# A change to a kernel

A Trainium2 kernel in Tile for eight cores. Each change is traced through the code before it is run; then its result is given, and at the end why.

## The inputs

From the reference program:

~~~python
kernel_name = 'mk_flamingo_gated_d1_seqx_r8_f839dc'
~~~

The reference program's inputs, by name, type and shape, before any split over the cores:

~~~text
x: bfloat16 [128, 64, 128]
ctx_1024: bfloat16 [128, 64, 128]
g_xattn: bfloat16 [1]
g_ffn: bfloat16 [1]
L0_xattn_Wq: bfloat16 [128, 128]
L0_xattn_bq: bfloat16 [128]
L0_xattn_Wk: bfloat16 [128, 128]
L0_xattn_bk: bfloat16 [128]
L0_xattn_Wv: bfloat16 [128, 128]
L0_xattn_bv: bfloat16 [128]
L0_xattn_Wo: bfloat16 [128, 128]
L0_xattn_bo: bfloat16 [128]
L0_ffn_gate_w: bfloat16 [8, 128]
L0_ffn_gate_b: bfloat16 [8]
L0_ffn_w0: bfloat16 [8, 256, 128]
L0_ffn_b0: bfloat16 [8, 256]
L0_ffn_w1: bfloat16 [8, 256, 128]
L0_ffn_b1: bfloat16 [8, 256]
L0_ffn_w2: bfloat16 [8, 128, 256]
L0_ffn_b2: bfloat16 [8, 128]
~~~

## The kernel

This version passes the check below.

~~~python
import numpy as np
import ml_dtypes
from contextlib import ExitStack
from concourse import mybir
F32 = mybir.dt.float32
F32R = mybir.dt.float32r
F16 = mybir.dt.float16
BF = mybir.dt.bfloat16
I32 = mybir.dt.int32
U32 = mybir.dt.uint32
ACT = mybir.ActivationFunctionType
ALU = mybir.AluOpType
AX = mybir.AxisListType
ENG = mybir.EngineType
NPBF = ml_dtypes.bfloat16
SCALE = 8.0 ** -0.5
SHIFT = 9.0
S_MAX = 19.8
N2_MAX = (S_MAX / SCALE) ** 2
def input_shard_spec():
    a = ("core_a", "core_b", "hbm")
    return {"x": (a, None, None), "ctx_1024": (a, None, None)}
def _consts():
    f = np.arange(128)
    d = f % 8
    inv = 1.0 / 10000.0 ** (np.arange(0, 8, 2, dtype=np.float64) / 8)
    th = inv[d % 4]
    sgn = np.where(d < 4, -1.0, 1.0)
    s = np.arange(64)
    cosk = np.cos(th[:, None] * s[None, :])
    sink = sgn[:, None] * np.sin(th[:, None] * s[None, :])
    mask = ((f[:, None] % 32) // 8 == np.arange(4)[None, :]).astype(np.float32)
    iota = np.tile(np.arange(8, dtype=np.float32), (128, 1))
    f32c = np.concatenate([cosk, sink, mask, iota], axis=1).astype(np.float32)
    ident = np.eye(128, dtype=np.float32)
    blk = (f[:, None] // 8 == np.arange(16)[None, :]).astype(np.float32)
    b16c = np.concatenate([ident, blk], axis=1)
    esel = np.zeros((8, 8, 128), np.float32)
    for e in range(8):
        esel[e, e, :] = 1.0
    return f32c, b16c.astype(NPBF), esel.reshape(8, 1024).astype(np.float16)
def kernel(tc, ins, outs):
    nc = tc.nc
    f32c, b16c, eselc = _consts()
    d_f32c = nc.inline_tensor(f32c, name="c_f32")
    d_b16c = nc.inline_tensor(b16c, name="c_b16")
    d_esel = nc.inline_tensor(eselc, name="c_esel")
    out = outs[0]
    with ExitStack() as st:
        cst = st.enter_context(tc.sbuf_pool(name="cst", bufs=1))
        wk0 = st.enter_context(tc.sbuf_pool(name="wk", bufs=2))
        gd0 = st.enter_context(tc.sbuf_pool(name="gd", bufs=2))
        class _Cur:
            pool = wk0
            def tile(self, *a, **k):
                return self.pool.tile(*a, **k)
        wk = _Cur()
        pp = st.enter_context(tc.psum_pool(name="pp", bufs=2))
        st.enter_context(tc.manual_schedule(engines={ENG.PE, ENG.Activation, ENG.DVE, ENG.Pool, ENG.SP}))
        V, A, P_, T_ = nc.vector, nc.scalar, nc.gpsimd, nc.tensor
        def big(name):
            return pp.tile([128, 2, 512], F32, name=name, tag="big", bufs=2)
        def mt(name, shape=(128, 512), dt=F32):
            return pp.tile(list(shape), dt, name=name, tag="m", bufs=4)
        def flat(t):
            return t[:].rearrange("p a b -> p (a b)")
        xd = ins["x"][:].rearrange("b s d -> (b s) d").rearrange("(h p j) d -> h p (j d)", h=2, p=128)
        x_sb = [cst.tile([128, 4, 128], BF, name=f"x{h}") for h in range(2)]
        wn = cst.tile([128, 4, 128], BF, name="wn")
        cb = cst.tile([128, 144], BF, name="cb")
        cf = cst.tile([128, 140], F32, name="cf")
        ctxT = cst.tile([128, 1024], BF, name="ctxT")
        brow = cst.tile([1, 4, 128], BF, name="brow")
        gs = cst.tile([128, 2], BF, name="gs")
        w0T = cst.tile([128, 2048], BF, name="w0T")
        w1T = cst.tile([128, 2048], BF, name="w1T")
        w2T = cst.tile([128, 2, 1024], BF, name="w2T")
        gw = cst.tile([8, 129], BF, name="gw")
        b2 = cst.tile([8, 128], BF, name="b2")
        esel = cst.tile([8, 8, 128], F16, name="esel")
        nc.sync.dma_start(out=flat(x_sb[0]), in_=xd[0])
        A.dma_start(out=cb[:], in_=d_b16c[:])
        nc.sync.dma_start_transpose(out=ctxT[:].unsqueeze(1), in_=ins["ctx_1024"][:].rearrange("b s d -> (b s) d"))
        A.dma_start(out=wn[:, 1], in_=ins["L0_xattn_Wk"][:])
        A.dma_start(out=wn[:, 0], in_=ins["L0_xattn_Wq"][:])
        nc.sync.dma_start(out=cf[:], in_=d_f32c[:])
        for i, n in enumerate(("bq", "bk", "bv", "bo")):
            (P_ if i < 2 else nc.sync).dma_start(out=brow[:, i], in_=ins["L0_xattn_" + n][:].unsqueeze(0))
        P_.dma_start(out=gs[:, 0:1], in_=ins["g_xattn"][:].unsqueeze(0).to_broadcast([128, 1]))
        nc.sync.dma_start(out=flat(x_sb[1]), in_=xd[1])
        nc.sync.dma_start(out=wn[:, 2], in_=ins["L0_xattn_Wv"][:])
        nc.sync.dma_start(out=wn[:, 3], in_=ins["L0_xattn_Wo"][:])
        nc.sync.dma_start_transpose(out=w1T[:].unsqueeze(1), in_=ins["L0_ffn_w1"][:].rearrange("e h d -> (e h) d"))
        nc.sync.dma_start_transpose(out=w0T[:].unsqueeze(1), in_=ins["L0_ffn_w0"][:].rearrange("e h d -> (e h) d"))
        wB = [cst.tile([128, 2048], BF, name=f"wB{i}") for i in range(2)]
        wrow = nc.dram_tensor("wrow", [2, 2048], BF)
        nc.sync.dma_start(out=wrow[1:2, :], in_=w1T[0:1, :])
        nc.sync.dma_start_transpose(out=w2T[:], in_=ins["L0_ffn_w2"][:].rearrange("e d h -> (e d) h"))
        nc.sync.dma_start(out=wrow[0:1, :], in_=w0T[0:1, :])
        nc.sync.dma_start(out=wB[1][:], in_=wrow[1:2, :].to_broadcast([128, 2048]))
        nc.sync.dma_start(out=wB[0][:], in_=wrow[0:1, :].to_broadcast([128, 2048]))
        P_.dma_start(out=gs[:, 1:2], in_=ins["g_ffn"][:].unsqueeze(0).to_broadcast([128, 1]))
        nc.sync.dma_start(out=gw[:, :128], in_=ins["L0_ffn_gate_w"][:])
        nc.sync.dma_start(out=gw[:, 128:129], in_=ins["L0_ffn_gate_b"][:].unsqueeze(1))
        nc.sync.dma_start(out=b2[:], in_=ins["L0_ffn_b2"][:])
        nc.sync.dma_start(out=esel[:].rearrange("p a b -> p (a b)"), in_=d_esel[:])
        cosk, sink = cf[:, 0:64], cf[:, 64:128]
        maskc = cf[:, 128:132]
        iota8 = cf[:, 132:140].unsqueeze(1).to_broadcast([128, 4, 8])
        idb = cb[:, 0:128]
        blk = cb[:, 128:144]
        nhalf = cst.tile([128, 4], F32, name="nhalf")
        P_.memset(nhalf[:], -0.5)
        orow = cst.tile([1, 128], BF, name="orow")
        P_.memset(orow[:], 1.0)
        vbr = [cst.tile([128, 4, 8, 2, 17], F16, name=f"vbr{h}") for h in range(2)]
        zrow = cst.tile([1, 512], BF, name="zrow")
        ones2 = cst.tile([128, 128], F32, name="ones2")
        woq = cst.tile([128, 4, 128], BF, name="woq")
        cq = cst.tile([128, 2, 4, 8, 16], F32, name="cq")
        idh = cst.tile([128, 128], F16, name="idh")
        idf = cst.tile([128, 128], F32, name="idf")
        tg = cst.tile([128, 2], F32, name="tg")
        htg = cst.tile([128, 2], F32, name="htg")
        shift = cst.tile([128, 1], F32, name="shift")
        V.memset(shift[:], -SHIFT)
        warm = cst.tile([128, 1], F32, name="warm")
        A.activation(out=warm[:], in_=shift[:], func=ACT.Tanh)
        def pool_prep0():
            for h in range(2):
                P_.memset(vbr[h][:].rearrange("p a b c d -> p (a b c d)"), 0.0)
                for c in range(2):
                    P_.memset(vbr[h][64 * c:64 * c + 64, :, :, c, 16].rearrange("p a b -> p (a b)"), 1.0)
            P_.memset(ones2[:], 1.0)
        def pool_prep2():
            P_.memset(woq[:].rearrange("p a b -> p (a b)"), 0.0)
            P_.memset(zrow[:], 0.0)
            P_.tensor_copy(out=idf[:], in_=idb)
        def pool_woq():
            for c in range(2):
                for hp in range(2):
                    dst = woq[:, c * 2 + hp].rearrange("p (i c d) -> p i c d", c=2, d=8)[:, :, c]
                    src = wn[:, 3].rearrange("p (i u d) -> p i u d", u=2, d=8)[:, :, hp]
                    P_.tensor_copy(out=dst, in_=src)
        wT = cst.tile([128, 4, 128], BF, name="wT")
        wrT = cst.tile([128, 2, 128], BF, name="wrT")
        woz = cst.tile([128, 4, 128], BF, name="woz")
        bias = cst.tile([128, 4], F32, name="bias")
        bob = cst.tile([128, 128], F32, name="bob")
        xb = [cst.tile([128, 4, 128], F32, name=f"xb{h}") for h in range(2)]
        bvc = cst.tile([128, 1], BF, name="bvc")
        gT = cst.tile([128, 8], F32, name="gT")
        ghl = cst.tile([128, 16], F16, name="ghl")
        w0p = cst.tile([128, 2048], F16, name="w0p")
        w1p = cst.tile([128, 2048], F16, name="w1p")
        def swap(dst, src, pre):
            s_ = src.rearrange(f"p {pre}(h t r) -> p {pre}h t r", t=2, r=4)
            d_ = dst.rearrange(f"p {pre}(h t r) -> p {pre}h t r", t=2, r=4)
            return [(d_[..., 0, :], s_[..., 1, :]), (d_[..., 1, :], s_[..., 0, :])]
        def wprep():
            wps = mt("wps", (128, 4, 128), BF)
            for i in range(2):
                T_.transpose(wps[:, i], wn[:, i], idb)
            A.activation(out=wT[:, 0:2], in_=wps[:, 0:2], func=ACT.Copy)
            for t in range(2):
                s_ = wps[:, 0:2].rearrange("p a (h t r) -> p (a h) t r", t=2, r=4)
                d_ = wrT[:].rearrange("p a (h t r) -> p (a h) t r", t=2, r=4)
                V.tensor_copy(out=d_[:, :, t], in_=s_[:, :, 1 - t])
        def bprep():
            br = cst.tile([1, 2, 128], BF, name="br")
            for t in range(2):
                s_ = brow[:, 0:2].rearrange("p a (h t r) -> p (a h) t r", t=2, r=4)
                d_ = br[:].rearrange("p a (h t r) -> p (a h) t r", t=2, r=4)
                V.tensor_copy(out=d_[:, :, t], in_=s_[:, :, 1 - t])
            H[0]["br"] = br
        def bprep2():
            br = H[0]["br"]
            bps = mt("bps", (128, 5))
            for i in range(2):
                T_.matmul(bps[:, i:i + 1], lhsT=brow[:, i], rhs=orow[:, 0:1], start=True, stop=True)
                T_.matmul(bps[:, 2 + i:3 + i], lhsT=br[:, i], rhs=orow[:, 0:1], start=True, stop=True)
            T_.matmul(bps[:, 4:5], lhsT=brow[:, 2], rhs=orow[:, 0:1], start=True, stop=True)
            V.tensor_copy(out=bias[:], in_=bps[:, 0:4])
            V.tensor_copy(out=bvc[:], in_=bps[:, 4:5])
        def wvprep():
            wps = mt("wpsv", (128, 128), BF)
            T_.transpose(wps[:], wn[:, 2], idb)
            A.activation(out=wT[:, 2], in_=wps[:], func=ACT.Copy)
        def woprep():
            wps = mt("wpso", (128, 5, 128), BF)
            for i in range(4):
                T_.transpose(wps[:, i], woq[:, i], idb)
            T_.transpose(wps[:, 4], wn[:, 3], idb)
            A.activation(out=flat(woz), in_=wps[:, 0:4].rearrange("p a b -> p (a b)"), func=ACT.Copy)
            A.activation(out=wT[:, 3], in_=wps[:, 4], func=ACT.Copy)
            bop = mt("bop", (128, 128))
            T_.matmul(bop[:], lhsT=orow[:], rhs=brow[:, 3], start=True, stop=False)
            T_.matmul(bop[:], lhsT=bvc[:].to_broadcast([128, 128]), rhs=wT[:, 3], start=False, stop=True)
            A.activation(out=bob[:], in_=bop[:], func=ACT.Copy, scale=tg[:, 0:1])
        def xbias(h):
                P_.tensor_tensor(out=xb[h][:], in0=x_sb[h][:], in1=bob[:].unsqueeze(1).to_broadcast([128, 4, 128]), op=ALU.add)
        def gprep():
            gf = cst.tile([8, 128], F32, name="gf")
            gwl = cst.tile([8, 1], F32, name="gwl")
            V.tensor_copy(out=gwl[:], in_=gw[:, 0:1])
            V.tensor_scalar(out=gf[:, 1:128], in0=gw[:, 1:128], scalar1=gwl[:], scalar2=None, op0=ALU.subtract)
            V.tensor_copy(out=gf[:, 0:1], in_=gw[:, 128:129])
            gps = mt("gps", (128, 8))
            T_.transpose(gps[:], gf[:], idf[0:8, 0:8])
            V.tensor_copy(out=gT[:], in_=gps[:])
            V.tensor_copy(out=ghl[:, 0:8], in_=gT[:])
            V.tensor_tensor(out=ghl[:, 8:16], in0=gT[:], in1=ghl[:, 0:8], op=ALU.subtract)
            A.activation(out=tg[:, 1:2], in_=gs[:, 1:2], func=ACT.Tanh)
            V.tensor_scalar(out=htg[:, 0:1], in0=tg[:, 1:2], scalar1=0.5, scalar2=None, op0=ALU.mult)
            V.tensor_scalar(out=htg[:, 1:2], in0=tg[:, 1:2], scalar1=-0.5, scalar2=None, op0=ALU.mult)
        def fold(i):
            src_, dst_ = (w0T, w1T)[i], (w0p, w1p)[i]
            for k in range(2):
                sl = slice(1024 * k, 1024 * k + 1024)
                P_.tensor_tensor(out=dst_[:, sl], in0=src_[:, sl], in1=wB[i][:, sl], op=ALU.subtract)
        def fold_b(i):
            P_.dma_start(out=(w0p, w1p)[i][0:1, :], in_=ins[("L0_ffn_b0", "L0_ffn_b1")[i]][:].rearrange("e h -> (e h)").unsqueeze(0))
        def ln_stats(src, name):
            stt = wk.tile([128, 4, 6], F32, name="stt" + name)
            mv = wk.tile([128, 4, 2], F32, name="mv" + name)
            for j in range(4):
                V.bn_stats(out=stt[:, j], in_=src[:, j])
            for j in range(4):
                V.bn_aggr(out=mv[:, j], in_=stt[:, j])
            ve = wk.tile([128, 4], F32, name="ve" + name)
            rs = wk.tile([128, 4], F32, name="rs" + name)
            V.tensor_scalar(out=ve[:], in0=mv[:, :, 1], scalar1=1e-5, scalar2=None, op0=ALU.add)
            P_.tensor_tensor(out=rs[:], in0=ve[:], in1=nhalf[:], op=ALU.pow)
            return mv, rs
        def ln_apply(st_, src, dst, engs):
            mv, rs = st_
            nm = wk.tile([128, 4], F32, name="nm")
            V.scalar_tensor_tensor(out=nm[:], in0=mv[:, :, 0], scalar=-1.0, in1=rs[:], op0=ALU.mult, op1=ALU.mult)
            for j in range(4):
                e_ = engs[j]
                if e_ is A:
                    A.activation(out=dst[:, j], in_=src[:, j], func=ACT.Identity, scale=rs[:, j:j + 1], bias=nm[:, j:j + 1])
                else:
                    e_.tensor_scalar(out=dst[:, j], in0=src[:, j], scalar1=rs[:, j:j + 1], scalar2=nm[:, j:j + 1], op0=ALU.mult, op1=ALU.add)
        H = [dict(), dict()]
        def ln_a(h):
            H[h]["lna"] = ln_stats(x_sb[h], "a")
        def ln_a2(h, engs):
            H[h]["xn"] = wk.tile([128, 4, 128], F16, name="xn")
            ln_apply(H[h]["lna"], x_sb[h], H[h]["xn"], engs)
        def xt_a(h):
            xps = mt("xps", (128, 4, 128), F16)
            for j in range(4):
                T_.transpose(xps[:, j], H[h]["xn"][:, j], idh[:])
            H[h]["xnT"] = wk.tile([128, 512], F16, name="xnT")
            A.activation(out=H[h]["xnT"][:], in_=flat(xps), func=ACT.Copy)
        def proj(h, i):
            rhs = H[h]["xnT"][:] if i == 0 else ctxT[:, 512 * h:512 * h + 512]
            pa, pb = mt("pa"), mt("pb")
            T_.matmul(pa[:], lhsT=wT[:, i], rhs=rhs, start=True, stop=True)
            T_.matmul(pb[:], lhsT=wrT[:, i], rhs=rhs, start=True, stop=True)
            H[h]["pab", i] = (pa, pb)
            if i == 0:
                sq = wk.tile([128, 512], BF, name="sqq")
                A.activation(out=sq[:], in_=pa[:], func=ACT.Square, bias=bias[:, 0:1])
                H[h]["sqq"] = sq
        def rope(h, i):
            pa, pb = H[h]["pab", i]
            t1 = wk.tile([128, 512], F16, name="t1")
            t2 = wk.tile([128, 512], F16, name="t2")
            if i == 0:
                v = lambda a: a
                ct, sn = [cq[:, t].rearrange("p j b u -> p (j b u)") for t in range(2)]
            else:
                v = lambda a: a.rearrange("p (b s) -> p b s", s=64)
                ct, sn = [t.unsqueeze(1).to_broadcast([128, 8, 64]) for t in (cosk, sink)]
            V.scalar_tensor_tensor(out=v(t1[:]), in0=v(pa[:]), scalar=bias[:, i:i + 1], in1=ct, op0=ALU.add, op1=ALU.mult)
            V.scalar_tensor_tensor(out=v(t2[:]), in0=v(pb[:]), scalar=bias[:, 2 + i:3 + i], in1=sn, op0=ALU.add, op1=ALU.mult)
            r = wk.tile([128, 512], F16, name="rqk"[0:1] + "qk"[i])
            V.tensor_tensor(out=r[:], in0=t1[:], in1=t2[:], op=ALU.add)
            if i == 1:
                km = wk.tile([128, 8], F32, name="km")
                kh = wk.tile([128, 8], F16, name="kh")
                V.tensor_reduce(out=km[:], in_=v(r[:]), axis=AX.X, op=ALU.add)
                P_.tensor_scalar(out=kh[:], in0=km[:], scalar1=1.0 / 64, scalar2=0.0, op0=ALU.mult, op1=ALU.add)
                rc = wk.tile([128, 512], F16, name="rc")
                P_.tensor_tensor(out=v(rc[:]), in0=v(r[:]), in1=kh[:].unsqueeze(2).to_broadcast([128, 8, 64]), op=ALU.subtract)
                r = rc
            H[h]["qk"[i]] = r
        def masks(h):
            q = H[h]["q"]
            qbd = wk.tile([128, 4, 512], F16, name="qbd")
            for j in range(4):
                if j == 3:
                    A.activation(out=qbd[:, j], in_=q[:], func=ACT.Copy, scale=maskc[:, j:j + 1])
                else:
                    V.tensor_scalar(out=qbd[:, j], in0=q[:], scalar1=maskc[:, j:j + 1], scalar2=None, op0=ALU.mult)
            H[h]["qbd"] = qbd
        def kguard(h):
            sq = wk.tile([128, 512], BF, name="sqk")
            A.activation(out=sq[:], in_=H[h]["k"][:], func=ACT.Square)
            nk = mt("nk", (16, 512))
            T_.matmul(nk[:], lhsT=blk, rhs=sq[:], start=True, stop=True)
            H[h]["nk"] = wk.tile([16, 8], F32, name="nkm")
            V.tensor_reduce(out=H[h]["nk"][:], in_=nk[:].rearrange("p (b s) -> p b s", s=64), axis=AX.X, op=ALU.max)
        def masks(h):
            q = H[h]["q"]
            qbd = wk.tile([128, 4, 512], F16, name="qbd")
            for j in range(4):
                if h == 1:
                    P_.tensor_scalar(out=qbd[:, j], in0=q[:], scalar1=maskc[:, j:j + 1], scalar2=0.0, op0=ALU.mult, op1=ALU.add)
                elif j == 3:
                    A.activation(out=qbd[:, j], in_=q[:], func=ACT.Copy, scale=maskc[:, j:j + 1])
                else:
                    V.tensor_scalar(out=qbd[:, j], in0=q[:], scalar1=maskc[:, j:j + 1], scalar2=None, op0=ALU.mult)
            H[h]["qbd"] = qbd
        flag = cst.tile([128, 1], I32, name="flag")
        safe = [cst.tile([128, 1], F32, name=f"safe{h}") for h in range(2)]
        cnt0 = cst.tile([128, 1], F32, name="cnt0")
        def qguard(h):
            nq = mt("nq", (16, 512))
            T_.matmul(nq[:], lhsT=blk, rhs=H[h]["sqq"][:], start=True, stop=True)
            nqm = wk.tile([16, 8], F32, name="nqm")
            V.tensor_reduce(out=nqm[:], in_=nq[:].rearrange("p (j b u) -> p b j u", j=4, b=8), axis=AX.XY, op=ALU.max)
            H[h]["nq"] = nqm
        def guard(h):
            nqm = H[h]["nq"]
            pr = wk.tile([16, 8], F32, name="pr")
            V.tensor_tensor(out=pr[:], in0=nqm[:], in1=H[h]["nk"][:], op=ALU.mult)
            pm = wk.tile([16, 1], F32, name="pm")
            V.tensor_reduce(out=pm[:], in_=pr[:], axis=AX.X, op=ALU.max)
            bd = wk.tile([16, 1], F32, name="bd")
            V.tensor_scalar(out=bd[:], in0=pm[:], scalar1=N2_MAX, scalar2=None, op0=ALU.is_gt)
            cps = mt("cps", (128, 1))
            T_.matmul(cps[:], lhsT=ones2[0:16, :], rhs=bd[:], start=True, stop=True)
            V.tensor_scalar(out=safe[h][:], in0=cps[:], scalar1=0.5, scalar2=SCALE, op0=ALU.is_lt, op1=ALU.mult)
            if h == 0:
                V.tensor_copy(out=cnt0[:], in_=cps[:])
            else:
                V.tensor_scalar(out=flag[:], in0=cps[:], scalar1=cnt0[:], scalar2=None, op0=ALU.add)
        def vproj(h):
            cT = ctxT[:, 512 * h:512 * h + 512]
            vps = mt("vps", (128, 4, 128))
            for p in range(4):
                for c in range(2):
                    T_.matmul(vps[64 * c:64 * c + 64, p], lhsT=cT[:, 256 * c + 64 * p:256 * c + 64 * p + 64], rhs=wT[:, 2],
                              start=True, stop=True)
            for c in range(2):
                s_ = slice(64 * c, 64 * c + 64)
                A.activation(out=vbr[h][s_, :, :, c, 0:16].rearrange("p a b d -> p (a b) d"),
                             in_=vps[s_].rearrange("p a (b d) -> p (a b) d", d=16), func=ACT.Copy, scale=tg[s_, 0:1])
        def qk_mm(h, u, rr, more=None):
            S = big("S")
            for r in range(2):
                for pi in range(2):
                    for c in range(2):
                        b = 4 * c + 2 * u + pi
                        R = slice(64 * rr + 32 * r, 64 * rr + 32 * r + 32)
                        rhs = H[h]["qbd"][R].rearrange("p s (j b u) -> p s j b u", j=4, b=8)[:, :, :, b]
                        o_ = S[64 * c:64 * c + 64, r, 256 * pi:256 * pi + 256].rearrange("p (s j u) -> p s j u", s=4, j=4)
                        T_.matmul(o_, lhsT=H[h]["k"][R, 64 * b:64 * b + 64], rhs=rhs, start=True, stop=more is None,
                                  skip_group_check=more is not None, tile_position=(64 * rr + 32 * r, 64 * c))
                    if more is not None:
                        more(S, r, pi)
            return S
        def expo(S, scale, bias_):
            P = wk.tile([128, 2, 2, 4, 64], F16, name="P", bufs=3)
            A.activation(out=P[:].rearrange("p r a s q -> p (r a s q)"), in_=flat(S), func=ACT.Exp, scale=scale, bias=bias_)
            return P
        def av(h, u, rr, P, os_):
            for pi in range(2):
                for r in range(2):
                    for sl in range(2):
                        i = 4 * rr + 2 * r + sl
                        T_.matmul(os_[pi][:, i], lhsT=P[:, r, pi, 2 * sl:2 * sl + 2].rearrange("p h q -> p (h q)"),
                                  rhs=vbr[h][:, 2 * u + pi, i].rearrange("p c d -> p (c d)"), start=True, stop=True)
        def norm(o):
            ov = o[:].rearrange("p i (c d) -> p (i c) d", c=2)
            rl = wk.tile([128, 16], F32, name="rl")
            V.reciprocal(out=rl[:], in_=ov[:, :, 16])
            a = wk.tile([128, 16, 8], F16, name="Ah", bufs=3)
            for hp in range(2):
                s_ = slice(64 * hp, 64 * hp + 64)
                V.tensor_tensor(out=a[s_], in0=ov[s_, :, 8 * hp:8 * hp + 8], in1=rl[s_].unsqueeze(2).to_broadcast([64, 16, 8]), op=ALU.mult)
            return a
        def tr(h, u, as_):
            tp = mt("tp", (128, 2, 128), F16)
            for pi in range(2):
                T_.transpose(tp[:, pi], as_[pi][:].rearrange("p a d -> p (a d)"), idh[:])
            A.activation(out=H[h]["T"][:, :, 2 * u:2 * u + 2], in_=tp[:].rearrange("p b (a u) -> p a b u", u=16), func=ACT.Copy)
        def x1_(h):
            xp = mt("xp", (128, 4, 128))
            for j in range(4):
                for hp in range(2):
                    for c in range(2):
                        T_.matmul(xp[64 * c:64 * c + 64, j], lhsT=H[h]["T"][:, hp * 4 + j].rearrange("p b u -> p (b u)"),
                                  rhs=woz[:, c * 2 + hp], start=(hp == 0), stop=(hp == 1), skip_group_check=True)
            V.tensor_tensor(out=flat(H[h]["x1"]), in0=flat(xp), in1=flat(xb[h]), op=ALU.add)
        def guarded(h):
            q, k = H[h]["q"], H[h]["k"]
            qs = wk.tile([128, 8, 4, 16], F16, name="t1")
            V.tensor_copy(out=qs[:], in_=q[:].rearrange("p (j b u) -> p b j u", j=4, b=8))
            kbd = wk.tile([128, 4, 512], F16, name="kbd", bufs=1)
            for j in range(4):
                V.tensor_scalar(out=kbd[:, j], in0=k[:], scalar1=maskc[:, j:j + 1], scalar2=None, op0=ALU.mult)
            cbo = wk.tile([128, 128], F32, name="cbo", bufs=1)
            V.memset(cbo[:], 0.0)
            for c in range(2):
                V.memset(cbo[64 * c:64 * c + 64, 64 * c:64 * c + 64], 1.0)
            idr = wk.tile([128, 64], F32, name="idr", bufs=1)
            V.tensor_tensor(out=idr[:], in0=idf[:, 0:64], in1=idf[:, 64:128], op=ALU.add)
            for u in range(2):
                os_ = [mt("og", (128, 8, 34)) for _ in range(2)]
                for rr in range(2):
                    M = big("M")
                    for r in range(2):
                        for pi in range(2):
                            for c in range(2):
                                b = 4 * c + 2 * u + pi
                                R = slice(64 * rr + 32 * r, 64 * rr + 32 * r + 32)
                                T_.matmul(M[64 * c:64 * c + 64, r, 256 * pi:256 * pi + 256].rearrange("p (s k) -> p s k", s=4),
                                          lhsT=qs[R, b].rearrange("p j u -> p (j u)"), rhs=kbd[R, :, 64 * b:64 * b + 64],
                                          start=True, stop=True, tile_position=(64 * rr + 32 * r, 64 * c))
                    mx = wk.tile([128, 16], F32, name="gmx")
                    V.tensor_reduce(out=mx[:], in_=M[:].rearrange("p r (a k) -> p (r a) k", k=64), axis=AX.X, op=ALU.max)
                    nx = wk.tile([128, 16], F32, name="gnx")
                    V.tensor_scalar(out=nx[:], in0=mx[:], scalar1=-1.0, scalar2=None, op0=ALU.mult)
                    R_ = wk.tile([128, 16, 64], F32, name="gR", bufs=1)
                    V.tensor_tensor(out=R_[:], in0=idr[:].unsqueeze(1).to_broadcast([128, 16, 64]),
                                    in1=nx[:].unsqueeze(2).to_broadcast([128, 16, 64]), op=ALU.mult)
                    def more(S, r, pi):
                        a = (r * 2 + pi) * 4
                        T_.matmul(S[:, r, 256 * pi:256 * pi + 256], lhsT=cbo[:], rhs=R_[:, a:a + 4].rearrange("p a q -> p (a q)"),
                                  start=False, stop=True, skip_group_check=True)
                    P = expo(qk_mm(h, u, rr, more), SCALE, 0.0)
                    av(h, u, rr, P, os_)
                tr(h, u, [norm(o) for o in os_])
        def ln_b1(h):
            H[h]["lnb"] = ln_stats(H[h]["x1"], "b")
        def ln_b2(h, engs):
            xn2 = wk.tile([128, 4, 128], F32, name="xn2")
            ln_apply(H[h]["lnb"], H[h]["x1"], xn2, engs)
            P_.memset(xn2[:, :, 0:1], 1.0)
            H[h]["xn2"] = xn2
        def xt_b(h):
            xps2 = mt("xps2", (128, 4, 128))
            for j in range(4):
                T_.transpose(xps2[:, j], H[h]["xn2"][:, j], idf[:])
            A.activation(out=H[h]["xT"][:], in_=flat(xps2), func=ACT.Copy)
            xlo = wk.tile([128, 512], F16, name="xlo")
            V.tensor_tensor(out=xlo[:], in0=flat(xps2), in1=H[h]["xT"][:], op=ALU.subtract)
            H[h]["xlo"] = xlo
        def gate(h):
            lgp = mt("lgp", (128, 4, 8))
            for j in range(4):
                hi, lo = H[h]["xT"][:, 128 * j:128 * j + 128], H[h]["xlo"][:, 128 * j:128 * j + 128]
                T_.matmul(lgp[:, j], lhsT=hi, rhs=ghl[:, 0:8], start=True, stop=False)
                T_.matmul(lgp[:, j], lhsT=hi, rhs=ghl[:, 8:16], start=False, stop=False)
                T_.matmul(lgp[:, j], lhsT=lo, rhs=ghl[:, 0:8], start=False, stop=True)
            lg = wk.tile([128, 4, 8], F32, name="lg")
            V.tensor_copy(out=lg[:], in_=lgp[:])
            mx = wk.tile([128, 4, 8], F32, name="mx")
            mi = wk.tile([128, 4, 8], U32, name="mi")
            for j in range(4):
                V.max(out=mx[:, j], in_=lg[:, j])
            dv = wk.tile([128, 4], F32, name="dv")
            V.tensor_tensor(out=dv[:], in0=mx[:, :, 0], in1=mx[:, :, 1], op=ALU.subtract)
            th = wk.tile([128, 4], F32, name="th")
            A.activation(out=th[:], in_=dv[:], func=ACT.Tanh, scale=0.5)
            for j in range(4):
                V.max_index(out=mi[:, j], in_max=mx[:, j], in_values=lg[:, j])
            mf = wk.tile([128, 4, 2], F32, name="mf")
            V.tensor_copy(out=mf[:], in_=mi[:, :, 0:2])
            ww = wk.tile([128, 2, 4], F32, name="ww")
            e_ = [wk.tile([128, 4, 8], F32, name=f"eq{r}") for r in range(2)]
            for r in range(2):
                V.tensor_tensor(out=e_[r][:], in0=iota8, in1=mf[:, :, r:r + 1].to_broadcast([128, 4, 8]), op=ALU.is_equal)
            for r in range(2):
                V.tensor_scalar(out=ww[:, r], in0=th[:], scalar1=htg[:, r:r + 1], scalar2=htg[:, 0:1], op0=ALU.mult, op1=ALU.add)
                V.tensor_tensor(out=e_[r][:], in0=e_[r][:], in1=ww[:, r].unsqueeze(2).to_broadcast([128, 4, 8]), op=ALU.mult)
            wt = wk.tile([128, 4, 8], F32, name="wt")
            V.tensor_tensor(out=wt[:], in0=e_[0][:], in1=e_[1][:], op=ALU.add)
            H[h]["wt"] = wt
        def wtr(h):
            wtp = mt("wtp", (8, 4, 128))
            for j in range(4):
                T_.transpose(wtp[:, j], H[h]["wt"][:, j], idf[:])
            V.tensor_copy(out=H[h]["wTt"][:], in_=wtp[:])
        wd = nc.dram_tensor("wd", [2, 8, 512], F16)
        wbb = [cst.tile([128, 8, 512], F16, name=f"wbb{h}") for h in range(2)]
        def wbc(h):
            nc.sync.dma_start(out=wd[h], in_=flat(H[h]["wTt"]))
            nc.sync.dma_start(out=wbb[h][:].rearrange("p e n -> p (e n)"),
                              in_=wd[h].rearrange("e n -> (e n)").unsqueeze(0).to_broadcast([128, 4096]))
        def xw_(h, e, mode):
            if mode == 0:
                wb = mt("wb")
                T_.matmul(wb[:], lhsT=esel[:, e], rhs=flat(H[h]["wTt"]), start=True, stop=True)
                V.tensor_tensor(out=H[h]["xw"][:, e], in0=H[h]["xT"][:], in1=wb[:], op=ALU.mult)
            else:
                (V if mode == 1 else P_).tensor_tensor(out=H[h]["xw"][:, e], in0=H[h]["xT"][:], in1=wbb[h][:, e], op=ALU.mult)
        def y0(h):
            y = pp.tile([128, 4, 128], F32, name="y", tag="m", bufs=4)
            T_.matmul(flat(y), lhsT=zrow[:, 0:128], rhs=zrow[:], start=True, stop=False, skip_group_check=True)
            for j in range(4):
                T_.matmul(y[:, j], lhsT=H[h]["wTt"][:, j], rhs=b2[:], start=False, stop=False, skip_group_check=True)
            H[h]["y"] = y
        def h1_(h, e):
            h1 = big("h1")
            for kk in range(2):
                T_.matmul(h1[:, kk], lhsT=w1p[:, e * 256 + kk * 128:e * 256 + kk * 128 + 128], rhs=H[h]["xT"][:], start=True, stop=True)
            s = wk.tile([128, 2, 512], BF, name="s", bufs=3)
            A.activation(out=flat(s), in_=flat(h1), func=ACT.Silu)
            H[h]["s", e] = s
        def h0_(h, e):
            a = wk.tile([128, 2, 512], BF, name="a", bufs=3)
            for kk in range(2):
                h0 = mt("h0")
                T_.matmul(h0[:], lhsT=w0p[:, e * 256 + kk * 128:e * 256 + kk * 128 + 128], rhs=H[h]["xw"][:, e], start=True, stop=True)
                V.tensor_tensor(out=a[:, kk], in0=h0[:], in1=H[h]["s", e][:, kk], op=ALU.mult)
            H[h]["a", e] = a
        def y_(h, e):
            y, a = H[h]["y"], H[h]["a", e]
            for kk in range(2):
                for j in range(4):
                    T_.matmul(y[:, j], lhsT=a[:, kk, 128 * j:128 * j + 128], rhs=w2T[:, kk, 128 * e:128 * e + 128],
                              start=False, stop=(e == 7 and kk == 1), skip_group_check=True)
        od = out[:].rearrange("b s d -> (b s) d").rearrange("(r h p j) d -> h p r (j d)", r=8, h=2, p=128)
        def send(h):
            yo = wk.tile([128, 512], BF, name="yo")
            V.tensor_tensor(out=yo[:], in0=flat(H[h]["y"]), in1=flat(H[h]["x1"]), op=ALU.add)
            every = cst.tile([128, 8, 512], BF, name=f"every{h}")
            with tc.collective(replica_groups=[list(range(8))], shared_outs=[every[:]], sems=1) as cc:
                (recv,) = cc.sems
                inc = cc.remote_dma_broadcast_einops(every[:], yo[:], remote_sem=recv, repeat="R p f -> S p R f")
                cc.wait_inc(recv, inc, acquire=[every[:]])
            nc.sync.dma_start(out=od[h], in_=every[:])
        def load_flag():
            H[0]["bad"] = nc.values_load(flag[0:1, 0:1], min_val=0, max_val=32)
        def maybe_guarded():
            with tc.If(H[0]["bad"] > 0):
                wk.pool = gd0
                guarded(0)
                x1_(0)
                ln_b1(0)
                ln_b2(0, (V, V, P_, P_))
                xt_b(0)
                gate(0)
                wtr(0)
                guarded(1)
                wk.pool = wk0
        V.tensor_copy(out=idh[:], in_=idb)
        Su, Os = {}, {}
        units = [(h, u, rr) for h in range(2) for u in range(2) for rr in range(2)]
        for h in range(2):
            H[h]["T"] = cst.tile([128, 8, 4, 16], F16, name=f"T{h}")
            H[h]["x1"] = cst.tile([128, 4, 128], F32, name=f"x1_{h}")
            H[h]["xT"] = cst.tile([128, 512], F16, name=f"xT{h}")
            H[h]["wTt"] = cst.tile([8, 4, 128], F16, name=f"wTt{h}")
            H[h]["xw"] = cst.tile([128, 8, 512], F16, name=f"xw{h}")
        def step_qk(n):
            h, u, rr = units[n]
            Su[n] = expo(qk_mm(h, u, rr), safe[h][:], shift[:])
        def step_av(n):
            h, u, rr = units[n]
            if rr == 0:
                Os[h, u] = [mt("o", (128, 8, 34)) for _ in range(2)]
            av(h, u, rr, Su[n], Os[h, u])
        def step_post(n):
            h, u, rr = units[n]
            Os[h, u] = [norm(o) for o in Os[h, u]]
        ln_a(0)
        wprep()
        bprep()
        ln_a(1)
        ln_a2(0, (V, A, V, A))
        proj(0, 1)
        bprep2()
        xt_a(0)
        pool_prep0()
        rope(0, 1)
        proj(0, 0)
        for t, src in enumerate((cosk, sink)):
            P_.tensor_copy(out=cq[:, t], in_=src.rearrange("p (u j) -> p j u", j=4).unsqueeze(2).to_broadcast([128, 4, 8, 16]))
        ln_a2(1, (P_, A, P_, A))
        rope(0, 0)
        kguard(0)
        qguard(0)
        masks(0)
        guard(0)
        proj(1, 1)
        step_qk(0)
        A.activation(out=tg[:, 0:1], in_=gs[:, 0:1], func=ACT.Tanh)
        wvprep()
        xt_a(1)
        rope(1, 1)
        vproj(0)
        step_qk(1)
        pool_prep2()
        pool_woq()
        proj(1, 0)
        step_av(0)
        rope(1, 0)
        step_qk(2)
        step_av(1)
        kguard(1)
        qguard(1)
        step_post(1)
        masks(1)
        step_qk(3)
        vproj(1)
        guard(1)
        fold(1)
        tr(0, 0, Os[0, 0])
        step_av(2)
        step_qk(4)
        fold_b(1)
        woprep()
        step_av(3)
        step_qk(5)
        step_post(3)
        xbias(0)
        step_av(4)
        step_qk(6)
        tr(0, 1, Os[0, 1])
        gprep()
        xbias(1)
        step_av(5)
        x1_(0)
        step_qk(7)
        ln_b1(0)
        step_post(5)
        step_av(6)
        ln_b2(0, (V, P_, V, P_))
        load_flag()
        fold(0)
        tr(1, 0, Os[1, 0])
        step_av(7)
        xt_b(0)
        step_post(7)
        gate(0)
        tr(1, 1, Os[1, 1])
        wtr(0)
        maybe_guarded()
        wbc(0)
        x1_(1)
        h1_(0, 0)
        fold_b(0)
        for e in range(3):
            xw_(0, e, 0)
        y0(0)
        ln_b1(1)
        for h in range(2):
            for e in range(8):
                if e < 7:
                    h1_(h, e + 1)
                elif h == 0:
                    h1_(1, 0)
                h0_(h, e)
                if h == 0 and e < 5:
                    xw_(0, e + 3, 1 + e % 2)
                if e > 0:
                    y_(h, e - 1)
                if h == 0 and e == 0:
                    ln_b2(1, (P_, P_, P_, P_))
                if h == 0 and e == 1:
                    xt_b(1)
                if h == 0 and e == 2:
                    gate(1)
                if h == 0 and e == 3:
                    wtr(1)
                    wbc(1)
                if h == 0 and e == 6:
                    xw_(1, 0, 1)
                    xw_(1, 1, 2)
                if h == 1 and e < 6:
                    xw_(1, e + 2, 1 + e % 2)
            if h == 0:
                y0(1)
            y_(h, 7)
            send(h)
~~~

## The check

Each version is built for the chip and then run in the instruction-level simulator with its race detector on. The run must end, and the outputs must be finite and agree with the reference within bounds. A version can fail by a data race, a semaphore race, a deadlock, NaN or inf, wrong values, a read of memory that it has not written, or a refusal by the build. The simulator fills memory that was never written with NaN and refuses most reads of bytes that still belong to an earlier tile. Tile gives a tile its slot at its first write; tiles of one tag take their slots in the order in which the code first writes them, while other ready work may be reordered; a deadlock over slots is found when the kernel is built.

## Change 1, to the kernel above

~~~diff
--- before.py
+++ after.py
@@ -84,12 +84,14 @@
         A.dma_start(out=wn[:, 1], in_=ins["L0_xattn_Wk"][:])
         A.dma_start(out=wn[:, 0], in_=ins["L0_xattn_Wq"][:])
         nc.sync.dma_start(out=cf[:], in_=d_f32c[:])
-        for i, n in enumerate(("bq", "bk", "bv", "bo")):
-            (P_ if i < 2 else nc.sync).dma_start(out=brow[:, i], in_=ins["L0_xattn_" + n][:].unsqueeze(0))
-        P_.dma_start(out=gs[:, 0:1], in_=ins["g_xattn"][:].unsqueeze(0).to_broadcast([128, 1]))
+        for i, n in enumerate(("bq", "bk")):
+            A.dma_start(out=brow[:, i], in_=ins["L0_xattn_" + n][:].unsqueeze(0))
         nc.sync.dma_start(out=flat(x_sb[1]), in_=xd[1])
         nc.sync.dma_start(out=wn[:, 2], in_=ins["L0_xattn_Wv"][:])
         nc.sync.dma_start(out=wn[:, 3], in_=ins["L0_xattn_Wo"][:])
+        for i, n in ((2, "bv"), (3, "bo")):
+            P_.dma_start(out=brow[:, i], in_=ins["L0_xattn_" + n][:].unsqueeze(0))
+        P_.dma_start(out=gs[:, 0:1], in_=ins["g_xattn"][:].unsqueeze(0).to_broadcast([128, 1]))
         nc.sync.dma_start_transpose(out=w1T[:].unsqueeze(1), in_=ins["L0_ffn_w1"][:].rearrange("e h d -> (e h) d"))
         nc.sync.dma_start_transpose(out=w0T[:].unsqueeze(1), in_=ins["L0_ffn_w0"][:].rearrange("e h d -> (e h) d"))
         wB = [cst.tile([128, 2048], BF, name=f"wB{i}") for i in range(2)]
@@ -127,11 +129,11 @@
         warm = cst.tile([128, 1], F32, name="warm")
         A.activation(out=warm[:], in_=shift[:], func=ACT.Tanh)
         def pool_prep0():
+            P_.memset(ones2[:], 1.0)
             for h in range(2):
                 P_.memset(vbr[h][:].rearrange("p a b c d -> p (a b c d)"), 0.0)
                 for c in range(2):
                     P_.memset(vbr[h][64 * c:64 * c + 64, :, :, c, 16].rearrange("p a b -> p (a b)"), 1.0)
-            P_.memset(ones2[:], 1.0)
         def pool_prep2():
             P_.memset(woq[:].rearrange("p a b -> p (a b)"), 0.0)
             P_.memset(zrow[:], 0.0)
@@ -175,13 +177,11 @@
             H[0]["br"] = br
         def bprep2():
             br = H[0]["br"]
-            bps = mt("bps", (128, 5))
+            bps = mt("bps", (128, 4))
             for i in range(2):
                 T_.matmul(bps[:, i:i + 1], lhsT=brow[:, i], rhs=orow[:, 0:1], start=True, stop=True)
                 T_.matmul(bps[:, 2 + i:3 + i], lhsT=br[:, i], rhs=orow[:, 0:1], start=True, stop=True)
-            T_.matmul(bps[:, 4:5], lhsT=brow[:, 2], rhs=orow[:, 0:1], start=True, stop=True)
             V.tensor_copy(out=bias[:], in_=bps[:, 0:4])
-            V.tensor_copy(out=bvc[:], in_=bps[:, 4:5])
         def wvprep():
             wps = mt("wpsv", (128, 128), BF)
             T_.transpose(wps[:], wn[:, 2], idb)
@@ -193,6 +193,9 @@
             T_.transpose(wps[:, 4], wn[:, 3], idb)
             A.activation(out=flat(woz), in_=wps[:, 0:4].rearrange("p a b -> p (a b)"), func=ACT.Copy)
             A.activation(out=wT[:, 3], in_=wps[:, 4], func=ACT.Copy)
+            bvp = mt("bvp", (128, 1))
+            T_.matmul(bvp[:], lhsT=brow[:, 2], rhs=orow[:, 0:1], start=True, stop=True)
+            A.activation(out=bvc[:], in_=bvp[:], func=ACT.Copy)
             bop = mt("bop", (128, 128))
             T_.matmul(bop[:], lhsT=orow[:], rhs=brow[:, 3], start=True, stop=False)
             T_.matmul(bop[:], lhsT=bvc[:].to_broadcast([128, 128]), rhs=wT[:, 3], start=False, stop=True)
@@ -296,9 +299,11 @@
                 else:
                     V.tensor_scalar(out=qbd[:, j], in0=q[:], scalar1=maskc[:, j:j + 1], scalar2=None, op0=ALU.mult)
             H[h]["qbd"] = qbd
+        def kguard_sq(h):
+            H[h]["sqk"] = wk.tile([128, 512], BF, name="sqk")
+            A.activation(out=H[h]["sqk"][:], in_=H[h]["k"][:], func=ACT.Square)
         def kguard(h):
-            sq = wk.tile([128, 512], BF, name="sqk")
-            A.activation(out=sq[:], in_=H[h]["k"][:], func=ACT.Square)
+            sq = H[h]["sqk"]
             nk = mt("nk", (16, 512))
             T_.matmul(nk[:], lhsT=blk, rhs=sq[:], start=True, stop=True)
             H[h]["nk"] = wk.tile([16, 8], F32, name="nkm")
@@ -478,13 +483,13 @@
             for r in range(2):
                 V.tensor_scalar(out=ww[:, r], in0=th[:], scalar1=htg[:, r:r + 1], scalar2=htg[:, 0:1], op0=ALU.mult, op1=ALU.add)
                 V.tensor_tensor(out=e_[r][:], in0=e_[r][:], in1=ww[:, r].unsqueeze(2).to_broadcast([128, 4, 8]), op=ALU.mult)
-            wt = wk.tile([128, 4, 8], F32, name="wt")
+            wt = wk.tile([128, 4, 8], F16, name="wt")
             V.tensor_tensor(out=wt[:], in0=e_[0][:], in1=e_[1][:], op=ALU.add)
             H[h]["wt"] = wt
         def wtr(h):
-            wtp = mt("wtp", (8, 4, 128))
-            for j in range(4):
-                T_.transpose(wtp[:, j], H[h]["wt"][:, j], idf[:])
+            wtp = mt("wtp", (8, 4, 128), F16)
+            for j in range(4):
+                T_.transpose(wtp[:, j], H[h]["wt"][:, j], idh[:])
             V.tensor_copy(out=H[h]["wTt"][:], in_=wtp[:])
         wd = nc.dram_tensor("wd", [2, 8, 512], F16)
         wbb = [cst.tile([128, 8, 512], F16, name=f"wbb{h}") for h in range(2)]
@@ -546,7 +551,6 @@
                 ln_b2(0, (V, V, P_, P_))
                 xt_b(0)
                 gate(0)
-                wtr(0)
                 guarded(1)
                 wk.pool = wk0
         V.tensor_copy(out=idh[:], in_=idb)
@@ -561,6 +565,12 @@
         def step_qk(n):
             h, u, rr = units[n]
             Su[n] = expo(qk_mm(h, u, rr), safe[h][:], shift[:])
+        def step_qk_mm(n):
+            h, u, rr = units[n]
+            Su[n] = qk_mm(h, u, rr)
+        def step_exp(n):
+            h, u, rr = units[n]
+            Su[n] = expo(Su[n], safe[h][:], shift[:])
         def step_av(n):
             h, u, rr = units[n]
             if rr == 0:
@@ -569,82 +579,88 @@
         def step_post(n):
             h, u, rr = units[n]
             Os[h, u] = [norm(o) for o in Os[h, u]]
+        pool_prep0()
         ln_a(0)
         wprep()
         bprep()
-        ln_a(1)
+        bprep2()
+        proj(0, 1)
         ln_a2(0, (V, A, V, A))
-        proj(0, 1)
-        bprep2()
+        for t, src in enumerate((cosk, sink)):
+            A.activation(out=cq[:, t], in_=src.rearrange("p (u j) -> p j u", j=4).unsqueeze(2).to_broadcast([128, 4, 8, 16]), func=ACT.Copy)
         xt_a(0)
-        pool_prep0()
         rope(0, 1)
         proj(0, 0)
-        for t, src in enumerate((cosk, sink)):
-            P_.tensor_copy(out=cq[:, t], in_=src.rearrange("p (u j) -> p j u", j=4).unsqueeze(2).to_broadcast([128, 4, 8, 16]))
-        ln_a2(1, (P_, A, P_, A))
+        proj(1, 1)
+        kguard_sq(0)
         rope(0, 0)
-        kguard(0)
         qguard(0)
         masks(0)
+        kguard(0)
+        step_qk_mm(0)
+        step_qk_mm(1)
+        ln_a(1)
         guard(0)
-        proj(1, 1)
-        step_qk(0)
+        step_exp(0)
+        step_exp(1)
+        ln_a2(1, (P_, A, P_, A))
         A.activation(out=tg[:, 0:1], in_=gs[:, 0:1], func=ACT.Tanh)
         wvprep()
+        vproj(0)
+        rope(1, 1)
         xt_a(1)
-        rope(1, 1)
-        vproj(0)
-        step_qk(1)
+        step_qk(2)
+        step_av(0)
+        proj(1, 0)
+        step_qk(3)
+        step_av(1)
+        kguard_sq(1)
+        rope(1, 0)
+        step_post(1)
+        masks(1)
+        qguard(1)
+        kguard(1)
+        step_qk_mm(4)
+        step_av(2)
+        step_qk_mm(5)
+        tr(0, 0, Os[0, 0])
+        step_av(3)
         pool_prep2()
         pool_woq()
-        proj(1, 0)
-        step_av(0)
-        rope(1, 0)
-        step_qk(2)
-        step_av(1)
-        kguard(1)
-        qguard(1)
-        step_post(1)
-        masks(1)
-        step_qk(3)
+        guard(1)
+        step_exp(4)
         vproj(1)
-        guard(1)
-        fold(1)
-        tr(0, 0, Os[0, 0])
-        step_av(2)
-        step_qk(4)
-        fold_b(1)
+        step_post(3)
+        step_exp(5)
         woprep()
-        step_av(3)
-        step_qk(5)
-        step_post(3)
         xbias(0)
         step_av(4)
         step_qk(6)
         tr(0, 1, Os[0, 1])
         gprep()
-        xbias(1)
         step_av(5)
+        step_qk(7)
         x1_(0)
-        step_qk(7)
         ln_b1(0)
         step_post(5)
         step_av(6)
         ln_b2(0, (V, P_, V, P_))
         load_flag()
-        fold(0)
         tr(1, 0, Os[1, 0])
         step_av(7)
         xt_b(0)
         step_post(7)
+        xbias(1)
+        tr(1, 1, Os[1, 1])
         gate(0)
-        tr(1, 1, Os[1, 1])
+        maybe_guarded()
+        x1_(1)
+        fold(1)
+        fold_b(1)
         wtr(0)
-        maybe_guarded()
+        h1_(0, 0)
         wbc(0)
-        x1_(1)
-        h1_(0, 0)
+        fold(0)
         fold_b(0)
         for e in range(3):
             xw_(0, e, 0)
~~~

### Trace

1. The diff, hunk by hunk.
   - DMA hunk: `bq`, `bk` move to the ACT queue; `bv`, `bo` and `g_xattn` are issued later, on Pool. Buffers `brow`, `gs`.
   - `pool_prep0`: the `ones2` memset moves to the front.
   - `bprep2`: `bps` shrinks to (128, 4) and loses the bv column.
   - `woprep`: a new `bvp` (128, 1), tag "m", copied by ScalarE to `bvc`.
   - `kguard` is split; `kguard_sq` stores `H[h]["sqk"]`.
   - `gate`: `wt` becomes F16. `wtr`: `wtp` becomes F16, with identity `idh`.
   - `maybe_guarded`: `wtr(0)` is dropped from inside the If.
   - New `step_qk_mm` and `step_exp` split `step_qk`.
   - The main order changes: `proj(1, 1)` moves up, `pool_prep2` moves down, and the only `wtr(0)` now comes after `maybe_guarded()`. `cq` is filled by ScalarE.

2. DMA hunk. `bprep` reads `brow[:, 0:2]` after the two ACT DMAs in code order. Columns 2 and 3 are read only in `woprep`, and `gs[:, 0:1]` only by the later Tanh. All have a writer traced ahead of the read, and Tile generates the semaphores. Nothing is left over here.

3. `ones2` is read by `guard`. `pool_prep0()` is now the first call of the main sequence, so both `ones2` and `vbr` are written before `guard(0)` and `step_av(0)`.

4. `bvc`: does its reader still follow a writer? In `woprep` the lines run `T_.matmul(bvp[:], lhsT=brow[:, 2] ...)`, `A.activation(out=bvc[:], in_=bvp[:] ...)`, then `lhsT=bvc[:].to_broadcast(...)`. The write precedes the read. ScalarE may read PSUM and write SBUF as bf16. `bps[:, 0:4]` is fully written by the two trips of the loop (columns 0, 2 and then 1, 3).

5. ScalarE fill of `cq`: the output is [128, 4, 8, 16] fp32 in SBUF; the input is `cf` viewed as j, b (step 0), u. The partition dimension is 128 on both sides. `rope(0, 0)` reads it later. This is an ordinary copy.

6. Tag "m" has 4 slots. Could the early `proj(1, 1)` lock them? First-write order is wps, bps, pa01, pb01, xps, pa00, pb00, pa11, pb11, nq0, nk0, cps0, wpsv, vps0. With strict rotation cps0 would want the slot of pa11, which is freed only by `rope(1, 1)`, after `guard(0)` on VectorE. But the passing code keeps `y` in one "m" slot while sixteen `h0` tiles pass, so any free slot serves. Count of live tiles: pa00, pb00, pa11, pb11 make 4. VectorE runs `rope(0, 0)` before the nq0 reduce, freeing two. Then nq0, nk0, cps0, wpsv and vps0 cycle through those two, each drained by VectorE or ScalarE before `rope(1, 1)` is needed.

7. Middle and later counts. `step_av(0)` holds 2 `o` tiles, and `proj(1, 0)` adds 2, making 4. Until `rope(1, 0)` only `step_qk(3)`, on tag "big", `step_av(1)`, on the same `o` tiles, and `kguard_sq(1)` follow, so no new "m" tile is asked for. With `o` of (0, 1) held, `tr(0, 0)`, cps1 and vps1 take the remaining two in turn. `woprep` follows `step_post(3)`. At the end `o` of (1, 1), tp and xps2 make at most 4.

8. Tag "big", 2 slots: `step_qk_mm(0)` and `step_qk_mm(1)` fill both; `step_exp(0)` and `step_exp(1)` free them before `step_qk(2)`. Trips 4 and 5 behave alike: between `step_qk_mm(4)` and `step_exp(4)` only S(5) is allocated. `P` has 3 buffers: P(3)'s slot is that of P(0), last read by `step_av(0)`, which precedes `step_qk(3)`. No cycle appears.

9. `pool_prep2` later: `idf` is first read in `gprep`, `woq` by `pool_woq` and then `woprep`, `zrow` in `y0`. All follow. `kguard(h)` reads `H[h]["sqk"]`, set by `kguard_sq(h)` earlier in both halves.

10. F16 gate weights: `wt` [128, 4, 8] F16, `idh` F16 and `wtp` F16 agree in dtype. `wtp` takes 4 × 128 × 2 = 1024 bytes, inside one 2 KiB bank. Each row of 128 two-byte elements starts at a multiple of 256 bytes, so pairs fill aligned words, the condition the Trainium skill's PSUM page gives for two-byte transposes. Rounding is not new, as `wTt` was F16 already.

11. `wtr(0)` after the If. Which tile does it read? `gate(0)` before the If runs with `wk.pool` equal to `wk0` and ends in `H[h]["wt"] = wt`, tile W. Then `maybe_guarded` traces, inside `tc.If(H[0]["bad"] > 0)`, `wk.pool = gd0` and another `gate(0)`. That call makes a second `wt` from pool "gd", tile G, and rebinds `H[0]["wt"]` to G. The rebinding is Python at trace time, so it happens whether or not the chip takes the branch.

12. After the block, `wtr(0)` executes `T_.transpose(wtp[:, j], H[h]["wt"][:, j], idh[:])` with G. G's only writer is `V.tensor_tensor(out=wt[:], ...)` inside the If. Before the change both `wtr(0)` calls wrote the fixed `wTt0`, one from W outside and one from G inside, so the fallthrough was covered. Now W has no reader, and G is written only when `bad > 0`.

13. Is the branch taken? `flag` sums groups whose squared norm product exceeds `N2_MAX`, that is a score bound of 19.8. It is built as a fallback; LayerNorm'd queries with ordinary weights should stay below. The printed lines do not give the data, so this stays likely, not proven. With the branch skipped, G's bytes in pool "gd" have no writer at all, since that pool is used only in the block.

14. Do other names leak the same way? `H[0]["x1"]`, `["xT"]`, `["T"]` and `["wTt"]` are fixed `cst` tiles. `["xn2"]`, `["xlo"]` and `["lnb"]` for half 0 are not read after the block. Only `["wt"]` escapes.

15. Weighing: slot counts and dtypes close. The one fault is the transpose at `wtr(0)`, which would read 4 × 8 F16 values per partition never written on the unguarded path. The read comes first; NaN in `wTt0`, `wd`, `xw` and `y` would only follow from it. The forecast is a read of unwritten memory, with NaN as the alternative label and a pass only if the drawn inputs trip the guard.

Verdict before the run: it reads memory that it has not written, or goes out of bounds (chance of passing: 8 in 100).

### Result

The version produced NaN or inf.

~~~text
concourse.bass_interp.WorkerFailure: Worker process crashed during simulation: 1 (exit code 1), 2 (exit code 1), 3 (exit code 1), 4 (exit code 1), 5 (exit code 1), 6 (exit code 1), 7 (exit code 1), 8 (exit code 1)
Worker 1 raised bass_rust.NonfiniteError: wtp_1272 has 4096 nan elements, 100%
(The other workers' errors are in this exception's `raised`, and on stderr.)
~~~

## Trying a fix

Steps 11 and 12 found this fault: `wtp_1272` is the F16 `wtp` of `wtr(0)`, and its 8 × 4 × 128 = 4096 NaN elements come from tile G, unwritten when the If is skipped. Both `gate(0)` calls need one fixed `wt`, so a single later `wtr(0)` serves both paths.

~~~diff
--- before.py
+++ after.py
@@ -484,7 +484,5 @@
                 V.tensor_scalar(out=ww[:, r], in0=th[:], scalar1=htg[:, r:r + 1], scalar2=htg[:, 0:1], op0=ALU.mult, op1=ALU.add)
                 V.tensor_tensor(out=e_[r][:], in0=e_[r][:], in1=ww[:, r].unsqueeze(2).to_broadcast([128, 4, 8]), op=ALU.mult)
-            wt = wk.tile([128, 4, 8], F16, name="wt")
-            V.tensor_tensor(out=wt[:], in0=e_[0][:], in1=e_[1][:], op=ALU.add)
-            H[h]["wt"] = wt
+            V.tensor_tensor(out=H[h]["wt"][:], in0=e_[0][:], in1=e_[1][:], op=ALU.add)
         def wtr(h):
             wtp = mt("wtp", (8, 4, 128), F16)
@@ -562,4 +560,5 @@
             H[h]["xT"] = cst.tile([128, 512], F16, name=f"xT{h}")
             H[h]["wTt"] = cst.tile([8, 4, 128], F16, name=f"wTt{h}")
+            H[h]["wt"] = cst.tile([128, 4, 8], F16, name=f"wt{h}")
             H[h]["xw"] = cst.tile([128, 8, 512], F16, name=f"xw{h}")
         def step_qk(n):
~~~

The first `gate(0)` always writes the fixed tile, and the guarded one overwrites it only when the branch runs, so `wtr(0)` reads written weights on either path. The two tiles take 64 bytes per partition each and replace slots in "wk" and "gd", so space does not grow. The code after `wtr(0)` has not been shown to run cleanly with the new order; its writers all stand ahead of their readers, which leaves a small risk. Chance of passing: 90 in 100.

The patched version passed the check.

The pass confirms that `wtr(0)` now reads written weights with the If skipped; the guarded path stayed untried, and the patched version was not run on a chip. The patch cures the fault and keeps the single `wtr(0)` after the If. It gives up only the pool slots of `wt`, for one fixed tile per half. Calling `wtr(0)` before the If and again inside it, as the original did, would also serve.

## Why change 1 failed

The rule comes from the code: a Python binding made while a conditional arm is traced outlives the arm, while the arm's writes happen only when it is taken. The original kernel was protected because each `wtr(0)` transposed the `wt` of its own path into the fixed `wTt0`.

On a chip the run would be harmed too, by the code: with the branch skipped, the computed gate weights are never read, and leftover bytes reach `wTt0`, `xw` and the output. This is not run.

The trace in hindsight. Steps 11 and 12 decided it and hold. Step 15 and the verdict ranked the labels wrongly: "The forecast is a read of unwritten memory, with NaN as the alternative label". No unwritten-read error was reported; the read returned the NaN fill, and it was caught in the transpose's output, ahead of `wTt0`, `wd`, `xw` and `y`. Step 9 lists `pool_woq` as a reader of `woq`, but it only writes that tile; the order it checked, memset before `pool_woq` before `woprep`, still stands. Step 13 left open whether the guard trips. The two runs together show the branch skipped: on a taken branch the "gd" tile would have been written, and a NaN computed by that gate would have reached the patched version as well. The patched version still carries the reordered slots of steps 6 to 8, so its pass settles those doubts for the check only.

To carry over. When a consumer moves past a runtime If whose traced body rebinds the Python name it reads, check that the tile bound last is written on the skipped path as well.
